# Sharing the fp16 residual split of the expert hidden layer between GpSimd and VectorE in steps without attention, with per-half semaphores, and a new place for the bias product on TensorE

A Trainium2 kernel in raw Bass, reviewed for correctness before it was run.

## The reference

~~~python
import numpy as np
import jax
import jax.numpy as jnp
def _softmax(x, axis=-1):
    return jax.nn.softmax(x, axis=axis)
def _gelu(x):
    return jax.nn.gelu(x, approximate=True)
def _silu(x):
    return jax.nn.silu(x)
def _sigmoid(x):
    return jax.nn.sigmoid(x)
def _layernorm(x, axis=-1, eps=1e-05):
    m = jnp.mean(x, axis=axis, keepdims=True)
    v = jnp.var(x, axis=axis, keepdims=True)
    return (x - m) / jnp.sqrt(v + eps)
def _scatter_add(tgt, idx, src, axis=0):
    return tgt.at[idx].add(src)
def _segment_sum(src, seg, n):
    return jax.ops.segment_sum(src, seg, n)
kernel_name = 'mk_macaron_d1_jaxref_r8_faa847'
def setup_inputs(seed: int=0):
    np.random.seed(seed)
    _w = jnp.asarray
    def _L0_attn_setup():
        import jax, jax.numpy as jnp
        import numpy as np
        NUM_HEADS = 16
        EMBED_DIM = 128
        HEAD_DIM = EMBED_DIM // NUM_HEADS
        def _split_heads(t):
            b, s, _ = t.shape
            return t.reshape(b, s, NUM_HEADS, HEAD_DIM).transpose(0, 2, 1, 3)
        key = jax.random.key(seed)
        ks = jax.random.split(key, 5)
        scale = 1.0 / np.sqrt(EMBED_DIM)
        return {'x': jax.random.normal(ks[0], (2, 256, EMBED_DIM), dtype=jnp.float32), 'q_proj': jax.random.normal(ks[1], (EMBED_DIM, EMBED_DIM), dtype=jnp.float32) * scale, 'k_proj': jax.random.normal(ks[2], (EMBED_DIM, EMBED_DIM), dtype=jnp.float32) * scale, 'v_proj': jax.random.normal(ks[3], (EMBED_DIM, EMBED_DIM), dtype=jnp.float32) * scale, 'out_proj': jax.random.normal(ks[4], (EMBED_DIM, EMBED_DIM), dtype=jnp.float32) * scale}
    _L0_attn_in = _L0_attn_setup()
    def _L0_ffn_setup():
        import jax, jax.numpy as jnp
        import numpy as np
        TOP_K = 2
        N_EXPERTS = 8
        key = jax.random.key(seed)
        k_x, k_g, k_w1, k_w2 = jax.random.split(key, 4)
        B, S, d_in, d_hid, d_out, E = (8, 256, 128, 256, 128, N_EXPERTS)
        s_gate = float(np.sqrt(6.0 / (d_in + E)))
        s_w1 = float(np.sqrt(6.0 / (d_in + d_hid)))
        s_w2 = float(np.sqrt(6.0 / (d_hid + d_out)))
        x = jax.random.normal(k_x, (B, S, d_in), dtype=jnp.float32)
        gate_W = jax.random.uniform(k_g, (d_in, E), jnp.float32, -s_gate, s_gate)
        W1 = jax.random.uniform(k_w1, (E, d_in, d_hid), jnp.float32, -s_w1, s_w1)
        b1 = jnp.zeros((E, d_hid), jnp.float32)
        W2 = jax.random.uniform(k_w2, (E, d_hid, d_out), jnp.float32, -s_w2, s_w2)
        b2 = jnp.zeros((E, d_out), jnp.float32)
        return {'x': x, 'gate_W': gate_W, 'W1': W1, 'b1': b1, 'W2': W2, 'b2': b2}
    _L0_ffn_in = _L0_ffn_setup()
    _d = {'L0_attn_x': _L0_attn_in['x'], 'L0_attn_q_proj': _L0_attn_in['q_proj'], 'L0_attn_k_proj': _L0_attn_in['k_proj'], 'L0_attn_v_proj': _L0_attn_in['v_proj'], 'L0_attn_out_proj': _L0_attn_in['out_proj'], 'L0_ffn_gate_W': _L0_ffn_in['gate_W'], 'L0_ffn_W1': _L0_ffn_in['W1'], 'L0_ffn_b1': _L0_ffn_in['b1'], 'L0_ffn_W2': _L0_ffn_in['W2'], 'L0_ffn_b2': _L0_ffn_in['b2']}
    _x0 = _d['L0_attn_x']
    _d['L0_attn_x'] = jax.random.normal(jax.random.fold_in(jax.random.key(seed), 1), (32, 256, 128), dtype=_x0.dtype)
    del _x0
    return _d
def reference(L0_attn_x, L0_attn_q_proj, L0_attn_k_proj, L0_attn_v_proj, L0_attn_out_proj, L0_ffn_gate_W, L0_ffn_W1, L0_ffn_b1, L0_ffn_W2, L0_ffn_b2):
    def _L0_attn_ref(x, q_proj, k_proj, v_proj, out_proj):
        import jax, jax.numpy as jnp
        import numpy as np
        NUM_HEADS = 16
        EMBED_DIM = 128
        HEAD_DIM = EMBED_DIM // NUM_HEADS
        def _split_heads(t):
            b, s, _ = t.shape
            return t.reshape(b, s, NUM_HEADS, HEAD_DIM).transpose(0, 2, 1, 3)
        q = _split_heads(x @ q_proj)
        k = _split_heads(x @ k_proj)
        v = _split_heads(x @ v_proj)
        scale = 1.0 / np.sqrt(HEAD_DIM).astype(np.float32)
        scores = jnp.einsum('bhid,bhjd->bhij', q, k) * scale
        s = scores.shape[-1]
        causal = jnp.tril(jnp.ones((s, s), dtype=bool))
        scores = jnp.where(causal, scores, jnp.float32(-jnp.inf))
        probs = jax.nn.softmax(scores, axis=-1)
        ctx = jnp.einsum('bhij,bhjd->bhid', probs, v)
        b = ctx.shape[0]
        ctx = ctx.transpose(0, 2, 1, 3).reshape(b, s, EMBED_DIM)
        return ctx @ out_proj
    def _L0_ffn_ref(x, gate_W, W1, b1, W2, b2):
        import jax, jax.numpy as jnp
        import numpy as np
        TOP_K = 2
        N_EXPERTS = 8
        E = W1.shape[0]
        d_in = x.shape[-1]
        d_out = W2.shape[-1]
        x_flat = x.reshape(-1, d_in)
        logits = x_flat @ gate_W
        gates = jax.nn.softmax(logits, axis=-1)
        tk_g, tk_i = jax.lax.top_k(gates, TOP_K)
        tk_g = tk_g / (jnp.sum(tk_g, axis=-1, keepdims=True) + 1e-08)
        cw = jnp.sum(jax.nn.one_hot(tk_i, E, dtype=x.dtype) * tk_g[..., None], axis=1)
        out = x_flat
        for e in range(E):
            h = jax.nn.relu(x_flat @ W1[e] + b1[e])
            out = out + cw[:, e:e + 1] * (h @ W2[e] + b2[e])
        return out.reshape(x.shape[:-1] + (d_out,))
    x = L0_attn_x
    x = x + 0.5 * _L0_ffn_ref(_layernorm(x, axis=-1), L0_ffn_gate_W, L0_ffn_W1, L0_ffn_b1, L0_ffn_W2, L0_ffn_b2)
    x = x + _L0_attn_ref(_layernorm(x, axis=-1), L0_attn_q_proj, L0_attn_k_proj, L0_attn_v_proj, L0_attn_out_proj)
    x = x + 0.5 * _L0_ffn_ref(_layernorm(x, axis=-1), L0_ffn_gate_W, L0_ffn_W1, L0_ffn_b1, L0_ffn_W2, L0_ffn_b2)
    return x
_drawn_inputs = setup_inputs
def setup_inputs(seed=0):
    import zlib
    import numpy as np
    out = dict(_drawn_inputs(seed))
    spreads = {'L0_ffn_b1': (0.0, 0.1), 'L0_ffn_b2': (0.0, 0.1)}
    factors = {}
    for name, (base, spread) in spreads.items():
        noise = np.random.default_rng([zlib.crc32(name.encode()), seed]).standard_normal(out[name].shape)
        drawn = base * np.exp(spread * noise) if base else spread * noise
        out[name] = jnp.asarray(drawn.astype(out[name].dtype))
    for name, factor in factors.items():
        out[name] = (out[name] * factor).astype(out[name].dtype)
    return out
~~~

## The kernel before

This version passed the check below.

Parts that the change does not touch are left out, as marked.

~~~python
import concourse.bass as bass
from concourse import mybir
from contextlib import ExitStack
fp32 = mybir.dt.float32
fp16 = mybir.dt.float16
bf16 = mybir.dt.bfloat16
ALU = mybir.AluOpType
ACT = mybir.ActivationFunctionType
AX = mybir.AxisListType
P = 128
NB, SEQ, D = 32, 256, 128
SB = SEQ // P
NBLK = NB * SB
E, HID = 8, 256
HC = HID // P
TB = 4
TT = TB * P
NT = NBLK // TB
H, HD = 16, 8
NG, NR = 4, 4
SLOT = 3 * HD
EPS = 1e-5
SCALE = 1.0 / float(HD) ** 0.5
WS = 8.0
BIG = -1.0e30
def ds(start, size):
    return bass.ds(start, size)
class Step:
    def __init__(self, b, par, cur, nxt, load, tail=True, here=True, maxima=True, proj=True, settle=False,
                 second=False, first_of_loop=False, opening=0):
        self.b, self.par, self.cur, self.nxt, self.load = b, par, cur, nxt, load
        self.tail, self.here, self.maxima, self.proj, self.settle = tail, here, maxima, proj, settle
        self.second, self.first_of_loop, self.opening = second, first_of_loop, opening
def fixed_steps(i):
    out = []
    for b in (2 * i, 2 * i + 1):
        even = b % 2 == 0
        cur, nxt = (i + 2, i - 1) if even else (i - 1, i + 3)
        out.append(Step(b, b % 2, cur if 0 <= cur < NT else None, nxt if 0 <= nxt < NT else None, not even,
                        tail=1 <= b <= NB, here=0 <= b < NB, maxima=-1 <= b < NB - 1, proj=-2 <= b < NB - 2,
                        settle=b >= NB - 1, second=not even))
    return out
def loop_steps(i):
    return [Step(i * 2, 0, i + 2, i - 1, False, first_of_loop=True),
            Step(i * 2 + 1, 1, i - 1, i + 3, True, second=True)]
def run_all(eng, step):
    none = dict(tail=False, here=False, maxima=False, proj=False)
    step(Step(-4, 0, None, 0, True, opening=1, **none))
    step(Step(-3, 1, 0, 1, True, opening=2, **none))
    for i in range(-1, 1):
        for st in fixed_steps(i):
            step(st)
    with eng.Fori(1, NT - 3) as i:
# ... lines 54 to 58 left out
def build(nc, x_in, q_proj, k_proj, v_proj, out_proj, gate_w, w1_in, b1_in, w2_in, b2_in, out):
# ... lines 60 to 62 left out
    with ctx:
        def sb(name, shape, dt):
            return ctx.enter_context(nc.sbuf_tensor(name, shape, dt))
        def sem(name):
            return ctx.enter_context(nc.semaphore(name))
# ... lines 68 to 73 left out
        w1 = [sb(f"w1_{k}", [P, E * HID], fp16) for k in ("hi", "lo")]
        w2f = sb("w2f", [P, E * HC * D], fp32)
        w2 = [sb(f"w2_{k}", [P, E * HC * D], fp16) for k in ("hi", "lo")]
        b1r = sb("b1r", [E * HC, P], fp32)
        b1 = sb("b1", [P, E * HC], fp32)
        b2f = sb("b2f", [96, D], fp32)
        b2 = sb("b2", [96, D], fp16)
# ... lines 81 to 85 left out
        SLOTS = {"qh": (0, 1), "ql": (2,), "kh": (0, 2), "kl": (1,)}
# ... lines 87 to 100 left out
        cwT = sb("cwT", [96, TT], fp16)
        hf = [sb(f"hf{i}", [P, HC, TT], fp32) for i in range(2)]
        hh = [sb(f"hh{i}", [P, HC, TT], fp16) for i in range(2)]
        hl = [sb(f"hl{i}", [P, HC, TT], fp16) for i in range(2)]
        spare = sb("spare", [P, 4], fp32)
        a_stats = sb("a_stats", [P, SB, 6], fp32)
# ... lines 107 to 116 left out
        mx = sb("mx", [P, SB, NR * NG], fp32)
        marr = sb("marr", [P, SB, NG, NR, 4 * HD], fp16)
        pt = [sb(f"pt{i}", [P, 3, 512], fp32) for i in range(2)]
        cT = sb("cT", [P, SEQ], fp32)
        rden = sb("rden", [P, SB, NG], fp32)
        cn = sb("cn", [P, SB, D], fp32)
        cnT = sb("cnT", [P, SEQ], fp32)
        ps = [ctx.enter_context(nc.psum_tensor(f"bank{i}", [P, 512], fp32)) for i in range(8)]
        b_z, b_y, b_ring, b_s, b_pv = ps[0:2], ps[2], ps[3:5], ps[5:7], ps[7]
        s_xin = sem("x_loaded")
        s_store = sem("x_final")
        s_out = sem("x_stored")
        s_var = sem("var")
        s_rstd = sem("rstd")
        s_xn = sem("xn")
        s_xTh = sem("xTh")
        s_shift = sem("shift")
        s_exp = sem("exp")
        s_cw = sem("cw")
        s_z = sem("z")
        s_hf = sem("hf")
        s_h = sem("h")
        s_y = sem("y")
        s_acc = sem("acc")
        s_avar = sem("a_var")
        s_arstd = sem("a_rstd")
        s_axn = sem("a_xn")
        s_ring_a = sem("ring_a")
        s_ring_d = sem("ring_d")
        s_free = [sem(f"free{i}") for i in range(2)]
        s_qkh = sem("qkh")
        s_marr = sem("marr")
        s_s = sem("s")
        s_e = sem("e")
        s_p = sem("p")
        s_pv = sem("pv")
        s_cT = sem("cT")
        s_ct = sem("ct")
        s_cn = sem("cn")
        s_dve = sem("dve")
        s_x = sem("x")
        s_norm = sem("norm")
# ... lines 159 to 166 left out
        with nc.Block() as block:
# ... lines 168 to 183 left out
            @block.gpsimd
            def _(pool):
                nc.gpsimd.memset(ident[:], 0.0)
                nc.gpsimd.memset(mask[:], 0.0).then_inc(s_izero, 1)
                nc.gpsimd.memset(neg_half[:], -0.5)
                for e in range(E):
                    nc.gpsimd.memset(order[:, :, e], float(E - e))
                pool.wait_ge(s_izero, 1)
                nc.gpsimd.affine_select(out=ident[:], in_=ident[:], compare_op=ALU.not_equal, fill=1.0, base=0,
                                        pattern=[[-1, P]], channel_multiplier=1).then_inc(s_ident, 1)
# ... lines 194 to 196 left out
            def _(pe):
                pe.wait_ge(s_ident, 1)
                pe.wait_ge(w_in[2], 80)
                nc.tensor.transpose(ps[0][:, 0:E * HC], b1r[:], ident[0:E * HC, 0:E * HC]).then_inc(s_b1, 1)
            @block.scalar
            def _(act):
# ... lines 203 to 205 left out
            def _(dve):
# ... lines 207 to 229 left out
                dve.wait_ge(s_b1, 1)
                nc.vector.tensor_scalar(b1[:], ps[0][:, 0:E * HC], WS, None, ALU.mult)
                nc.vector.tensor_scalar(b2[:], b2f[:], WS * WS, None, ALU.mult).then_inc(s_own, 1)
                dve.wait_ge(s_own, 1)
                nc.vector.scalar_tensor_tensor(out=b2[64:96, :], in0=b2f[64:96, :], scalar=WS * WS,
                                               in1=b2[64:96, :], op0=ALU.mult, op1=ALU.subtract)
        with nc.Block() as block:
            @block.sync
            def _(sp):
                with sp.Fori(1, NT) as t:
                    sp.wait_ge(s_xin, t * 16)
                    sp.dma_start(x[:, ds(t * TT, TT)].rearrange("p (k d) -> p k d", d=D),
                                 xin_v[:, ds(t * TB, TB), :]).then_inc(s_xin, 16)
                sp.wait_ge(s_store, 1)
                sp.sem_inc(s_store, -1)
                with sp.Fori(0, NT) as t:
                    sp.wait_ge(s_store, 1)
                    sp.sem_inc(s_store, -1)
                    sp.dma_start(out_v[:, ds(t * TB, TB), :],
                                 x[:, ds(t * TT, TT)].rearrange("p (k d) -> p k d", d=D)).then_inc(s_out, 16)
                sp.wait_ge(s_out, NT * 16)
            @block.tensor
            def _(pe):
                def first_product(par, e):
                    for c in range(HC):
                        pe.wait_ge(s_h, 1)
                        pe.sem_inc(s_h, -1)
                        w = slice(e * HID + c * P, e * HID + (c + 1) * P)
                        nc.tensor.matmul(b_z[c][:, :], w1[0][:, w], xTh[par][:], start=True, stop=False)
                        nc.tensor.matmul(b_z[c][:, :], w1[0][:, w], xTl[par][:], start=False, stop=False)
                        nc.tensor.matmul(b_z[c][:, :], w1[1][:, w], xTh[par][:],
                                         start=False, stop=True).then_inc(s_z, 1)
                def second_product(e, followed, final):
                    if not followed:
                        pe.wait_ge(s_h, HC)
                    pe.wait_ge(s_acc, 1)
                    pe.sem_inc(s_acc, -1)
                    if final:
                        pe.sem_inc(s_store, 1)
                    for j in range(TB):
                        o, t = b_y[:, j * P:(j + 1) * P], slice(j * P, (j + 1) * P)
                        for c in range(HC):
                            w = slice((e * HC + c) * D, (e * HC + c + 1) * D)
                            nc.tensor.matmul(o, hh[e % 2][:, c, t], w2[0][:, w], start=(c == 0), stop=False)
                            nc.tensor.matmul(o, hh[e % 2][:, c, t], w2[1][:, w], start=False, stop=False)
                            last = nc.tensor.matmul(o, hl[e % 2][:, c, t], w2[0][:, w],
                                                    start=False, stop=(c == HC - 1))
                    last.then_inc(s_y, 1)
                def blocks(bank, n=SB):
                    return [b_ring[bank][:, j * P:(j + 1) * P] for j in range(n)]
                def f_tr():
                    pe.wait_ge(s_xn, 1)
                    pe.sem_inc(s_xn, -1)
                    pe.wait_ge(s_free[1], 1)
                    pe.sem_inc(s_free[1], -1)
# ... lines 285 to 294 left out
                def f_cwT():
# ... lines 296 to 303 left out
                    last.then_inc(s_ring_a, 1)
                def f_bias():
                    pe.wait_ge(s_free[1], 1)
                    pe.sem_inc(s_free[1], -1)
# ... lines 308 to 342 left out
                def a_max(par, r, part, bank):
# ... lines 344 to 346 left out
                    o = b_ring[bank]
                    for n, g in enumerate(range(NG) if part == 0 else (2 * part - 2, 2 * part - 1)):
                        if part == 0:
                            nc.tensor.matmul(o[:, n * P:(n + 1) * P], qs[par][rows, g, 0:P], ks[par][rows, g, 0:P],
                                             start=True, stop=False, tile_position=(32 * r, 0),
                                             skip_group_check=True)
                        else:
                            nc.tensor.matmul(o[:, n * SEQ:(n + 1) * SEQ], qs[par][rows, g, P:SEQ],
                                             ks[par][rows, g, :], start=True, stop=False,
                                             tile_position=(32 * r, 0), skip_group_check=True)
                    if part == 0:
                        o, m = o[:, :], mask[:].rearrange("p i k -> p (i k)")
                    else:
                        o, m = o[:, :].rearrange("p (i k) -> p i k", k=SEQ)[:, :, P:SEQ], mask[:, 0:2, :]
                    nc.tensor.matmul(o, ident_b[:], m, start=False, stop=True,
                                     skip_group_check=True).then_inc(s_ring_d, 1)
                def a_m(u):
                    if u == 0:
                        pe.wait_ge(s_marr, 1)
# ... lines 366 to 374 left out
                def a_scores(par, r, part):
# ... lines 376 to 378 left out
                    bank = b_s[(3 * r + part) % 2]
                    for n, g in enumerate(range(NG) if part == 2 else (2 * part, 2 * part + 1)):
                        if part == 2:
                            last = nc.tensor.matmul(bank[:, n * P:(n + 1) * P], ks[par][rows, g, P:SEQ],
                                                    qs[par][rows, g, P:SEQ], start=True, stop=True,
                                                    tile_position=(32 * r, 0))
                        else:
                            last = nc.tensor.matmul(bank[:, n * SEQ:(n + 1) * SEQ], ks[par][rows, g, 0:P],
                                                    qs[par][rows, g, :], start=True, stop=True,
# ... lines 388 to 409 left out
                def a_tail_a():
                    pe.wait_ge(s_cn, 1)
                    pe.wait_ge(s_free[1], 1)
                    pe.sem_inc(s_free[1], -1)
                    for j, o in enumerate(blocks(1)):
                        last = nc.tensor.transpose(o, cn[:, j, :], ident[:])
                    last.then_inc(s_ring_a, 1)
                def a_tail_b():
                    pe.wait_ge(s_free[1], 1)
                    pe.sem_inc(s_free[1], -1)
                    for j, o in enumerate(blocks(1)):
                        last = nc.tensor.matmul(o, cnT[:, j * P:(j + 1) * P], wo[:], start=True, stop=True)
                    last.then_inc(s_ring_d, 1)
                def ahead(st, s):
                    if s == 0 and st.here and st.settle:
                        for k in range(2):
                            pe.wait_ge(s_free[k], 1)
                    if s % 2 == 0 and st.here:
                        a_scores(st.par, s // 2, 0)
                        a_scores(st.par, s // 2, 1)
                def between(st, s):
                    m, other = st.maxima, 1 - st.par
                    if s % 2 == 0 and (st.here if s else st.tail):
                        a_ct()
                    if s == 0:
                        if m:
                            a_max(other, 0, 2, 0)
                    if s == 1:
                        if m:
                            a_max(other, 0, 1, 0)
                        if st.tail:
                            a_tail_b()
                    if s == 2:
                        if m:
                            a_max(other, 1, 2, 0)
                        if st.proj:
                            a_tr()
                    if s == 3:
                        if m:
                            a_max(other, 2, 2, 0)
                        if st.proj:
                            a_qk()
                    if s == 4:
                        if m:
                            a_max(other, 3, 1, 0)
                        if st.nxt is not None:
                            f_logit()
                    if s == 5 and st.cur is not None:
                        f_cwT()
                    if s == 6 and m:
                        a_m(1)
                    if s == 7 and st.proj:
                        a_stack(2)
                        a_stack(3)
                def behind(st, s):
                    par, m, other = st.par, st.maxima, 1 - st.par
                    if s % 2 == 0 and st.here:
                        a_scores(par, s // 2, 2)
                    if s % 2 == 1 and st.here:
                        a_pv(par, s // 2)
                    if s == 3 and st.nxt is not None:
                        f_tr()
                    if s == 0:
                        if m:
                            a_max(other, 0, 0, 0)
                        if st.tail:
                            a_tail_a()
                    if s in (1, 2) and m:
                        a_max(other, s, 0, 0)
                        a_max(other, s, 1, 1)
                    if s == 3 and m:
                        a_max(other, 3, 0, 0)
                    if s == 4 and m:
                        a_max(other, 3, 2, 0)
                    if s == 5:
                        if m:
                            a_m(0)
                        if st.cur is not None:
                            f_bias()
                    if s == 6 and st.proj:
                        a_stack(0)
                        a_stack(1)
                    if s == 7 and st.proj:
                        a_v()
                state = {"second": False}
                def step(st):
                    for s in range(E):
                        ahead(st, s)
                        if st.cur is not None and s < E - 1:
                            first_product(st.par, s + 1)
                        if s == E - 1 and st.opening == 1:
                            pe.wait_ge(s_wl[0], 1)
                        if s == 0 and st.opening == 2:
                            pe.wait_ge(s_wl[1], 1)
                            pe.wait_ge(w_in[3], 64)
                        if st.nxt is not None and s == E - 1:
                            first_product(1 - st.par, 0)
                        between(st, s)
                        if st.cur is not None:
                            second_product(s, s < E - 1 or st.nxt is not None,
                                           s == 0 and (state["second"] or st.first_of_loop))
                            state["second"] = s == E - 1 and st.second
                        behind(st, s)
                run_all(pe, step)
                pe.wait_ge(s_acc, 1)
                pe.sem_inc(s_acc, -1)
                pe.sem_inc(s_store, 1)
            @block.scalar
            def _(act):
                def relu(par, e):
                    for c in range(HC):
                        act.wait_ge(s_z, 1)
                        act.sem_inc(s_z, -1)
                        b = b1[:, e * HC + c:e * HC + c + 1]
                        nc.scalar.activation(hh[par][:, c, :], b_z[c][:, :], ACT.Relu, bias=b)
                        nc.scalar.activation(hf[par][:, c, :], b_z[c][:, :], ACT.Relu, bias=b).then_inc(s_hf, 1)
                def exp(r, part):
                    act.wait_ge(s_s, 1)
                    act.sem_inc(s_s, -1)
                    nc.scalar.activation(pt[r % 2][:, part, :], b_s[(3 * r + part) % 2][:, :], ACT.Exp,
                                         scale=SCALE).then_inc(s_e, 1)
                def contexts():
                    act.wait_ge(s_pv, 1)
                    act.sem_inc(s_pv, -1)
                    nc.scalar.copy(cT[:], b_pv[:, 0:SEQ]).then_inc(s_cT, 1)
                def stack(par, u):
                    act.wait_ge(s_ring_a, 1)
                    act.sem_inc(s_ring_a, -1)
                    bank, half = 1 - u % 2, u // 2
                    if u % 2 == 0:
                        nc.scalar.copy(qs[par][:, 2 * half:2 * half + 2, :].rearrange("p g t -> p (g t)"),
                                       b_ring[bank][:, :]).then_inc(s_free[bank], 1)
                    else:
                        nc.scalar.activation(ks[par][:, 2 * half:2 * half + 2, :].rearrange("p g t -> p (g t)"),
                                             b_ring[bank][:, :], ACT.Identity,
                                             bias=kones[:, 0:1]).then_inc(s_free[bank], 1)
                def step(st):
                    for s in range(E):
                        if s % 2 == 0 and (st.here if s else st.tail):
                            contexts()
                        if s % 2 == 0 and st.here:
                            exp(s // 2, 0)
                        if st.cur is not None and s < E - 1:
                            relu((s + 1) % 2, s + 1)
                        if st.nxt is not None and s == E - 1:
                            relu(0, 0)
                        if s % 2 == 0 and st.here:
                            exp(s // 2, 1)
                        if s == 2 and st.proj:
# ... lines 559 to 561 left out
                        if s == 3 and st.proj:
                            act.wait_ge(s_ring_a, 1)
                            act.sem_inc(s_ring_a, -1)
                            nc.scalar.copy(qkh[:].rearrange("p a t -> p (a t)"), b_ring[1][:, :]).then_inc(s_qkh, 1)
                        if s == 5 and st.cur is not None:
                            act.wait_ge(s_ring_a, 1)
                            act.sem_inc(s_ring_a, -1)
                            nc.scalar.copy(cwT[:], b_ring[1][0:96, :]).then_inc(s_free[1], 1)
                        if s == 7 and st.proj:
                            stack(st.par, 2)
                            stack(st.par, 3)
                        if s % 2 == 0 and st.here:
                            exp(s // 2, 2)
                        if s == 0 and st.tail:
                            act.wait_ge(s_ring_a, 1)
                            act.sem_inc(s_ring_a, -1)
                            nc.scalar.copy(cnT[:], b_ring[1][:, 0:SEQ]).then_inc(s_free[1], 1)
                        if s == 3 and st.nxt is not None:
                            act.wait_ge(s_ring_a, 1)
                            act.sem_inc(s_ring_a, -1)
                            nc.scalar.copy(xT[:], b_ring[1][:, :])
                            nc.scalar.copy(xTh[1 - st.par][:], b_ring[1][:, :]).then_inc(s_xTh, 1)
                        if s == 3 and st.opening == 1:
                            act.wait_ge(w_in[1], 16)
                            nc.scalar.activation(w2[0][:], w2f[:], ACT.Copy, scale=WS).then_inc(s_wh[1], 1)
                        if s == 4 and st.nxt is not None:
                            act.wait_ge(s_shift, 1)
                            act.sem_inc(s_shift, -1)
# ... lines 590 to 603 left out
            def _(dve):
# ... lines 605 to 608 left out
                    for j in range(n):
                        last = nc.vector.bn_stats(st_[:, j, :], x[:, ds(base + j * P, P)])
                    last.then_inc(s, 1)
                def norm_aggr(n, st_, mv_, s):
                    dve.wait_ge(s, 1)
                    dve.sem_inc(s, -1)
                    for j in range(n):
                        last = nc.vector.bn_aggr(mv_[:, j, :], st_[:, j, :])
                    last.then_inc(s, 1)
                def norm_var(mv_, veps_, s, s_out_):
                    dve.wait_ge(s, 1)
                    dve.sem_inc(s, -1)
                    nc.vector.tensor_scalar_add(veps_[:], mv_[:, :, 1], EPS).then_inc(s_out_, 1)
                def norm_apply(base, n, mv_, rstd_, out_, s_in, s):
                    dve.wait_ge(s_in, 1)
                    dve.sem_inc(s_in, -1)
                    for j in range(n):
                        last = nc.vector.tensor_scalar(out_[:, j, :], x[:, ds(base + j * P, P)], mv_[:, j, 0:1],
                                                       rstd_[:, j:j + 1], ALU.subtract, ALU.mult)
                    last.then_inc(s, 1)
                def weigh(t, par, e):
                    dve.wait_ge(s_y, 1)
                    dve.sem_inc(s_y, -1)
                    dve.wait_ge(s_x, 1)
                    dve.sem_inc(s_x, -1)
                    for j in range(TB):
                        xs = x[:, ds(t * TT + j * P, P)]
                        last = nc.vector.scalar_tensor_tensor(out=xs, in0=b_y[:, j * P:(j + 1) * P],
                                                              scalar=cw[par][:, j, e:e + 1], in1=xs,
                                                              op0=ALU.mult, op1=ALU.add)
                    last.then_inc(s_acc, 1)
                    mark()
                S, W = small, wide
                def row(i):
                    return S[:, i, :]
                def over(i):
                    return S[:, i, :].unsqueeze(2).to_broadcast([P, TB, E])
                LG = b_ring[1][:, 0:TB * E].rearrange("p (j e) -> p j e", e=E)
                def gate_max():
                    dve.wait_ge(s_ring_d, 1)
                    dve.sem_inc(s_ring_d, -1)
                    nc.vector.reduce_max(row(0), LG, AX.X).then_inc(s_gate, 1)
                def gate_shift():
                    dve.wait_ge(s_gate, 1)
                    dve.sem_inc(s_gate, -1)
                    nc.vector.tensor_tensor(W[:, 0], LG, over(0), ALU.subtract).then_inc(s_shift, 1)
                    nc.vector.memset(spare[:, 3:4], 0.0).then_inc(s_free[1], 1)
                def gate_sum():
# ... lines 657 to 700 left out
                def gate_parts(par):
# ... lines 702 to 704 left out
                    nc.vector.tensor_copy(cw3[:, :, 2, 0:E], half[:])
                    nc.vector.tensor_scalar(cw[par][:], half[:], 1.0 / (WS * WS), None,
                                            ALU.mult).then_inc(s_gate, 1)
                def gate_low():
                    dve.wait_ge(s_gate, 1)
                    dve.sem_inc(s_gate, -1)
                    nc.vector.tensor_tensor(cw3[:, :, 1, 0:E], half[:], cw3[:, :, 0, 0:E],
                                            ALU.subtract).then_inc(s_cw, 1)
                def f_init(t):
                    dve.wait_ge(s_x, 1)
                    dve.sem_inc(s_x, -1)
                    xs = x[:, ds(t * TT, TT)]
                    nc.vector.scalar_tensor_tensor(out=xs, in0=xn[:].rearrange("p j d -> p (j d)"), scalar=0.5,
                                                   in1=xs, op0=ALU.mult, op1=ALU.add).then_inc(s_x, 1)
                def f_bias(t):
                    dve.wait_ge(s_ring_d, 1)
                    dve.sem_inc(s_ring_d, -1)
# ... lines 722 to 727 left out
                def a_max(r, part, bank):
                    dve.wait_ge(s_ring_d, 1)
                    dve.sem_inc(s_ring_d, -1)
                    if part == 0:
                        o = mx[:, 0, NG * r:NG * r + NG]
                        s = b_ring[bank][:, :].rearrange("p (i k) -> p i k", k=P)
                    else:
                        o = mx[:, 1, NG * r + 2 * part - 2:NG * r + 2 * part]
                        s = b_ring[bank][:, :].rearrange("p (i k) -> p i k", k=SEQ)
                    nc.vector.reduce_max(o, s, AX.X).then_inc(s_free[bank], 1)
                def a_marr():
# ... lines 739 to 741 left out
                    for j in range(SB):
                        last = nc.vector.tensor_scalar(marr[:, j, :, :, SLOT],
                                                       mx[:, j, :].rearrange("p (r g) -> p g r", g=NG),
                                                       -1.0, None, ALU.mult)
                    last.then_inc(s_marr, 1)
                def a_m(par, u):
                    dve.wait_ge(s_ring_d, 1)
                    dve.sem_inc(s_ring_d, -1)
                    q = qs[par][:, 2 * u:2 * u + 2, :].rearrange("p g t -> p (g t)")
                    nc.vector.tensor_tensor(q, q, b_ring[u][:, :], ALU.add).then_inc(s_free[u], 1)
                CT = b_pv[:, SEQ:2 * SEQ].rearrange("p (j g c) -> p j g c", j=SB, g=NG)
# ... lines 753 to 760 left out
                                            CT[:, :, :, 0:HD], rden[:].unsqueeze(3).to_broadcast([P, SB, NG, HD]),
                                            ALU.mult).then_inc(s_cn, 1)
                def a_residual(b):
                    dve.wait_ge(s_ring_d, 1)
                    dve.sem_inc(s_ring_d, -1)
                    dve.wait_ge(s_x, 1)
                    dve.sem_inc(s_x, -1)
                    xs = x[:, ds(b * SEQ, SEQ)]
                    nc.vector.tensor_tensor(xs, b_ring[1][:, 0:SEQ], xs, ALU.add).then_inc(s_free[1], 1)
                    mark()
                def split_w(n):
                    dve.wait_ge(s_wh[n], 1)
                    w, wf = ((w1, w1f), (w2, w2f))[n]
                    nc.vector.scalar_tensor_tensor(out=w[1][:], in0=wf[:], scalar=WS, in1=w[0][:],
                                                   op0=ALU.mult, op1=ALU.subtract).then_inc(s_wl[n], 1)
                def step(st):
                    m, f = st.maxima, st.nxt is not None
                    new = 1 - st.par
                    def weigh_(s):
                        if st.cur is not None:
                            weigh(st.cur, st.par, s)
                    if st.tail:
                        a_inverse()
                    if m:
                        a_max(0, 2, 0)
                    if st.tail:
                        a_divide(3)
                    weigh_(0)
                    if m:
                        a_max(0, 0, 0)
                    if st.proj:
                        norm_stats((st.b + 2) * SEQ, SB, a_stats, s_anorm)
                        norm_aggr(SB, a_stats, a_mv, s_anorm)
                        norm_var(a_mv, a_veps, s_anorm, s_avar)
                    if m:
                        a_max(0, 1, 0)
                    if st.tail:
                        a_residual(st.b - 1)
                    if st.proj:
                        norm_apply((st.b + 2) * SEQ, SB, a_mv, a_rstd, a_xn, s_arstd, s_axn)
                    weigh_(1)
# ... lines 802 to 804 left out
                    if f:
# ... lines 806 to 810 left out
                        norm_stats(st.nxt * TT, TB, stats, s_norm)
                    if st.here:
                        a_inverse()
                    if m:
                        a_max(1, 2, 0)
                    if f:
                        norm_aggr(TB, stats, mv, s_norm)
                    if st.here:
                        a_divide(0)
                    if f:
# ... lines 821 to 831 left out
                    if st.proj:
                        dve.wait_ge(s_qkh, 1)
                        dve.sem_inc(s_qkh, -1)
                        nc.vector.tensor_tensor(qkl[:].rearrange("p a t -> p (a t)"), b_ring[1][:, :],
                                                qkh[:].rearrange("p a t -> p (a t)"),
                                                ALU.subtract).then_inc(s_free[1], 1)
                    weigh_(3)
                    if m:
                        a_max(3, 0, 0)
                    if f:
                        dve.wait_ge(s_xTh, 1)
                        dve.sem_inc(s_xTh, -1)
                        nc.vector.tensor_tensor(xTl[new][:], xT[:], xTh[new][:], ALU.subtract).then_inc(s_free[1], 1)
                    if st.here:
                        a_inverse()
                    if m:
                        a_max(3, 1, 0)
                    if st.here:
                        a_divide(1)
                    if f:
# ... lines 852 to 869 left out
                    if m:
                        a_m(new, 0)
                    if f:
                        ranks(3, 4)
                    if st.cur is not None:
                        f_bias(st.cur)
                    if f:
                        largest(4, 4)
                    if st.here:
                        a_inverse()
                    if m:
                        a_m(new, 1)
                    if st.here:
                        a_divide(2)
                    weigh_(6)
# ... lines 885 to 889 left out
                        ranks(7, 8)
                        largest(8, 6)
                        equals(8, 6, 9)
                        gate_total()
                        gate_keep()
                        gate_half()
                        gate_parts(new)
                        gate_low()
                    weigh_(7)
                    if f:
                        f_init(st.nxt)
                for s in s_free + [s_acc, s_cn, s_x]:
                    dve.sem_inc(s, 1)
                run_all(dve, step)
            @block.gpsimd
            def _(pool):
                def rsqrt(s_in, out_, in_, n, s):
                    pool.wait_ge(s_in, 1)
                    pool.sem_inc(s_in, -1)
                    nc.gpsimd.tensor_tensor(out_[:], in_[:], neg_half[:, 0:n], ALU.pow).then_inc(s, 1)
                def split_h(par):
                    for c in range(HC):
                        pool.wait_ge(s_hf, 1)
                        pool.sem_inc(s_hf, -1)
                        nc.gpsimd.tensor_tensor(hl[par][:, c, :], hf[par][:, c, :], hh[par][:, c, :],
                                                ALU.subtract).then_inc(s_h, 1)
                def causal(r, part):
                    pool.wait_ge(s_e, 1)
                    pool.sem_inc(s_e, -1)
                    n, w = (4, P) if part == 2 else (2, SEQ)
                    v = pt[r % 2][:, part, :].rearrange("p (i q) -> p i q", q=w)[:, :, 0:P]
                    nc.gpsimd.affine_select(out=v, in_=v, compare_op=ALU.is_ge, fill=0.0, base=0,
                                            pattern=[[0, n], [1, P]], channel_multiplier=-1).then_inc(s_p, 1)
                def step(st):
                    for s in range(E):
                        if s % 2 == 0 and st.here:
                            causal(s // 2, 0)
                        if st.cur is not None and s < E - 1:
                            split_h((s + 1) % 2)
                        if st.nxt is not None and s == E - 1:
                            split_h(0)
                        if s == 2 and st.nxt is not None:
                            rsqrt(s_var, rstd, veps, TB, s_rstd)
                        if s % 2 == 0 and st.here:
                            causal(s // 2, 1)
                            causal(s // 2, 2)
                        if s == 0 and st.proj:
                            rsqrt(s_avar, a_rstd, a_veps, SB, s_arstd)
                pool.sem_inc(s_h, HC)
                pool.sem_inc(s_p, 2)
                run_all(pool, step)
_INS = ['L0_attn_x', 'L0_attn_q_proj', 'L0_attn_k_proj', 'L0_attn_v_proj', 'L0_attn_out_proj', 'L0_ffn_gate_W',
        'L0_ffn_W1', 'L0_ffn_b1', 'L0_ffn_W2', 'L0_ffn_b2']
_OUTS = [((32, 256, 128), 'float32')]
def kernel(**inputs):
    import numpy as _np
    import concourse.bacc as _bacc
    from concourse import mybir as _mybir
    from concourse.bass_utils import run_bass_kernel_spmd as _run
    nc = _bacc.Bacc("TRN2", target_bir_lowering=False, num_devices=1)
    arrays, args = {}, []
    for name in _INS:
        a = _np.ascontiguousarray(inputs[name])
        arrays[f"in_{name}_dram"] = a
        args.append(nc.dram_tensor(f"in_{name}_dram", a.shape, _mybir.dt.from_np(a.dtype), kind="ExternalInput").ap())
    for i, (shape, dtype) in enumerate(_OUTS):
        dt = _mybir.dt.from_np(_np.dtype(dtype))
        args.append(nc.dram_tensor(f"out_{i}_dram", shape, dt, kind="ExternalOutput").ap())
    build(nc, *args)
# ... lines 959 to 961 left out
~~~

## The change

In steps that run expert work but no attention scores or maxima, GpSimd's `hl = hf - hh` subtraction paces the expert pipeline while VectorE has time to spare. The change marks such steps `alone` and gives half 1 of that subtraction to VectorE, just before each `weigh`, while GpSimd keeps half 0. `s_hf` and `s_h` become one semaphore per half, so that each half can be handed over separately. On TensorE, `f_bias` moves from the end of slot 5 to slot 6, behind the first two score products, so that ScalarE's exponentials get their input sooner.

~~~diff
--- before.py
+++ after.py
@@ -29,8 +29,9 @@
     def __init__(self, b, par, cur, nxt, load, tail=True, here=True, maxima=True, proj=True, settle=False,
                  second=False, first_of_loop=False, opening=0):
         self.b, self.par, self.cur, self.nxt, self.load = b, par, cur, nxt, load
         self.tail, self.here, self.maxima, self.proj, self.settle = tail, here, maxima, proj, settle
+        self.alone = not (here or maxima)
         self.second, self.first_of_loop, self.opening = second, first_of_loop, opening
 def fixed_steps(i):
     out = []
     for b in (2 * i, 2 * i + 1):
@@ -133,10 +134,10 @@
         s_shift = sem("shift")
         s_exp = sem("exp")
         s_cw = sem("cw")
         s_z = sem("z")
-        s_hf = sem("hf")
-        s_h = sem("h")
+        s_hf = [sem(f"hf{c}") for c in range(HC)]
+        s_h = [sem(f"h{c}") for c in range(HC)]
         s_y = sem("y")
         s_acc = sem("acc")
         s_avar = sem("a_var")
         s_arstd = sem("a_rstd")
@@ -251,18 +252,19 @@
             @block.tensor
             def _(pe):
                 def first_product(par, e):
                     for c in range(HC):
-                        pe.wait_ge(s_h, 1)
-                        pe.sem_inc(s_h, -1)
+                        pe.wait_ge(s_h[c], 1)
+                        pe.sem_inc(s_h[c], -1)
                         w = slice(e * HID + c * P, e * HID + (c + 1) * P)
                         nc.tensor.matmul(b_z[c][:, :], w1[0][:, w], xTh[par][:], start=True, stop=False)
                         nc.tensor.matmul(b_z[c][:, :], w1[0][:, w], xTl[par][:], start=False, stop=False)
                         nc.tensor.matmul(b_z[c][:, :], w1[1][:, w], xTh[par][:],
                                          start=False, stop=True).then_inc(s_z, 1)
                 def second_product(e, followed, final):
                     if not followed:
-                        pe.wait_ge(s_h, HC)
+                        for c in range(HC):
+                            pe.wait_ge(s_h[c], 1)
                     pe.wait_ge(s_acc, 1)
                     pe.sem_inc(s_acc, -1)
                     if final:
                         pe.sem_inc(s_store, 1)
@@ -426,8 +428,10 @@
                             pe.wait_ge(s_free[k], 1)
                     if s % 2 == 0 and st.here:
                         a_scores(st.par, s // 2, 0)
                         a_scores(st.par, s // 2, 1)
+                    if s == 6 and st.cur is not None:
+                        f_bias()
                 def between(st, s):
                     m, other = st.maxima, 1 - st.par
                     if s % 2 == 0 and (st.here if s else st.tail):
                         a_ct()
@@ -480,13 +484,10 @@
                     if s == 3 and m:
                         a_max(other, 3, 0, 0)
                     if s == 4 and m:
                         a_max(other, 3, 2, 0)
-                    if s == 5:
-                        if m:
-                            a_m(0)
-                        if st.cur is not None:
-                            f_bias()
+                    if s == 5 and m:
+                        a_m(0)
                     if s == 6 and st.proj:
                         a_stack(0)
                         a_stack(1)
                     if s == 7 and st.proj:
@@ -521,9 +522,9 @@
                         act.wait_ge(s_z, 1)
                         act.sem_inc(s_z, -1)
                         b = b1[:, e * HC + c:e * HC + c + 1]
                         nc.scalar.activation(hh[par][:, c, :], b_z[c][:, :], ACT.Relu, bias=b)
-                        nc.scalar.activation(hf[par][:, c, :], b_z[c][:, :], ACT.Relu, bias=b).then_inc(s_hf, 1)
+                        nc.scalar.activation(hf[par][:, c, :], b_z[c][:, :], ACT.Relu, bias=b).then_inc(s_hf[c], 1)
                 def exp(r, part):
                     act.wait_ge(s_s, 1)
                     act.sem_inc(s_s, -1)
                     nc.scalar.activation(pt[r % 2][:, part, :], b_s[(3 * r + part) % 2][:, :], ACT.Exp,
@@ -625,8 +626,13 @@
                     for j in range(n):
                         last = nc.vector.tensor_scalar(out_[:, j, :], x[:, ds(base + j * P, P)], mv_[:, j, 0:1],
                                                        rstd_[:, j:j + 1], ALU.subtract, ALU.mult)
                     last.then_inc(s, 1)
+                def split_h(par):
+                    dve.wait_ge(s_hf[1], 1)
+                    dve.sem_inc(s_hf[1], -1)
+                    nc.vector.tensor_tensor(hl[par][:, 1, :], hf[par][:, 1, :], hh[par][:, 1, :],
+                                            ALU.subtract).then_inc(s_h[1], 1)
                 def weigh(t, par, e):
                     dve.wait_ge(s_y, 1)
                     dve.sem_inc(s_y, -1)
                     dve.wait_ge(s_x, 1)
@@ -777,8 +783,10 @@
                     m, f = st.maxima, st.nxt is not None
                     new = 1 - st.par
                     def weigh_(s):
                         if st.cur is not None:
+                            if st.alone and s < E - 1:
+                                split_h((s + 1) % 2)
                             weigh(st.cur, st.par, s)
                     if st.tail:
                         a_inverse()
                     if m:
@@ -906,14 +914,14 @@
                 def rsqrt(s_in, out_, in_, n, s):
                     pool.wait_ge(s_in, 1)
                     pool.sem_inc(s_in, -1)
                     nc.gpsimd.tensor_tensor(out_[:], in_[:], neg_half[:, 0:n], ALU.pow).then_inc(s, 1)
-                def split_h(par):
-                    for c in range(HC):
-                        pool.wait_ge(s_hf, 1)
-                        pool.sem_inc(s_hf, -1)
+                def split_h(par, halves):
+                    for c in halves:
+                        pool.wait_ge(s_hf[c], 1)
+                        pool.sem_inc(s_hf[c], -1)
                         nc.gpsimd.tensor_tensor(hl[par][:, c, :], hf[par][:, c, :], hh[par][:, c, :],
-                                                ALU.subtract).then_inc(s_h, 1)
+                                                ALU.subtract).then_inc(s_h[c], 1)
                 def causal(r, part):
                     pool.wait_ge(s_e, 1)
                     pool.sem_inc(s_e, -1)
                     n, w = (4, P) if part == 2 else (2, SEQ)
@@ -924,19 +932,20 @@
                     for s in range(E):
                         if s % 2 == 0 and st.here:
                             causal(s // 2, 0)
                         if st.cur is not None and s < E - 1:
-                            split_h((s + 1) % 2)
+                            split_h((s + 1) % 2, (0,) if st.alone else (0, 1))
                         if st.nxt is not None and s == E - 1:
-                            split_h(0)
+                            split_h(0, (0, 1))
                         if s == 2 and st.nxt is not None:
                             rsqrt(s_var, rstd, veps, TB, s_rstd)
                         if s % 2 == 0 and st.here:
                             causal(s // 2, 1)
                             causal(s // 2, 2)
                         if s == 0 and st.proj:
                             rsqrt(s_avar, a_rstd, a_veps, SB, s_arstd)
-                pool.sem_inc(s_h, HC)
+                for c in range(HC):
+                    pool.sem_inc(s_h[c], 1)
                 pool.sem_inc(s_p, 2)
                 run_all(pool, step)
 _INS = ['L0_attn_x', 'L0_attn_q_proj', 'L0_attn_k_proj', 'L0_attn_v_proj', 'L0_attn_out_proj', 'L0_ffn_gate_W',
         'L0_ffn_W1', 'L0_ffn_b1', 'L0_ffn_W2', 'L0_ffn_b2']
~~~

## The check

The check is the build for the chip, then a run in the instruction-level simulator with its race detector on. The run must end, and the outputs must be finite and agree with the reference within bounds. The ways it can end:

A. it passes
B. a data race: two accesses to the same memory (SBUF, PSUM or DRAM) that nothing orders, a PSUM bank conflict among them
C. a semaphore race: a wait that different increments can meet, or an increment or clear that is not ordered with a wait and can change what the wait sees
D. deadlock or hang: instructions wait on each other for ever, whether the build finds the cycle, the simulator stops, or the run times out
E. NaN or inf turns up in an output or on the way
F. wrong values: finite, but they differ from the reference by more than the check allows
G. a read of memory that was never written or still holds another tile's data, or an access out of bounds
H. the build refuses the kernel: no space, an operand or instruction that the hardware rules do not allow, or a check of the builder such as low-precision accumulation
I. the chip stops the program with an error

## The review, before the run

**Which steps change.** `alone = not (here or maxima)` holds for b = -4, -3, -2, 32 and 33. Of these, b = -3 (cur 0, nxt 1), b = -2 (cur 1) and b = 33 (cur 15) have a `cur`. In each, VectorE does seven half-1 splits and GpSimd seven half-0 splits. The slot 7 split of `nxt`'s expert 0 stays on GpSimd with `(0, 1)`. Increments and decrements of `s_hf[c]` and `s_h[c]` balance.

**`s_h[1]`: two producers, one consumer. Safe.** A split of expert e+1 follows `relu`, which follows `first_product(e+1)` for that half. TensorE has by then done `pe.sem_inc(s_h[c], -1)`. At most one token exists, whichever engine adds it.

**`s_hf[1]`: one producer, two consumers. Least trusted.** ScalarE adds every token. VectorE and GpSimd both run `wait_ge(s_hf[1], 1)` and then `sem_inc(-1)`. Before the change only GpSimd waited on `s_hf`, so its own program order separated the tokens. Each handover now needs the old consumer's decrement ordered before the new consumer's wait.

- **-4 to -3.** Slot 7 of step -4 runs `relu(0, 0)`, whose half-1 token is meant for GpSimd's `split_h(0, (0, 1))`. GpSimd takes it only after it has issued its half-0 subtract. VectorE finishes `gate_low` and `f_init`. With no tail, maxima or projection in step -3, it goes straight to `split_h(1)` and waits for the same value of 1. Nothing in VectorE's path depends on GpSimd's split. `weigh(0)` does, through `s_y`, but `split_h` runs before it. Expert 0's token can therefore satisfy the wait meant for expert 1. VectorE would then read `hf[1][:, 1, :]` before ScalarE has written it.
- **-3 to -2 and 32 to 33.** Same pattern, GpSimd to VectorE.
- **Inside -3, slots 6 to 7.** VectorE owns expert 7's token, and GpSimd owns the token of the next tile's expert 0. GpSimd reaches its `s_hf[1]` wait after `s_hf[0]` of expert 0. That follows `first_product` half 0, which waits only for `s_h[0]`. The TensorE chain before it needs `weigh(5)`, and VectorE's `split_h` of expert 7 comes after `weigh(5)`. VectorE's decrement is therefore not ordered before GpSimd's wait.
- **-2 to -1.** Safe: `second_product(7, ...)` is not followed and waits for both `s_h[c]` before later products are issued.

Likely timing favours the right order. At the -4 to -3 handover, VectorE probably still has gate work and `f_init` left when the token appears. The margin is about a microsecond and no semaphore enforces it, so a detector that checks orderings should object even if the values come out right.

**Data buffers, given the intended tokens.**
- `hl[par]` half 1: VectorE overwrites it after the previous `weigh`, whose `s_y` wait covers the last `second_product` reading that buffer. Safe.
- `hf` and `b_z` reuse: the next `first_product` of that half waits for `s_h[c]`. Safe.
- `second_product` reads both halves after both `s_h[c]` waits. Safe.

**New cycles.** `weigh_(s)` now also needs `relu(s+1)`. Its product precedes `second_product(s)`, which `weigh(s)` already needed. ScalarE's slot 4 `s_shift` wait must be served before `weigh_(5)`. It is, because `f_cwT` needs `gate_shift`'s `s_free[1]` before `second_product(5)`. No cycle found.

**`f_bias` move.** Ring order stays `f_cwT`, `a_m(0)`, `f_bias`, `a_m(1)`, matching VectorE. The scores now ahead of it use `b_s`, not the ring. Their tokens should be present already, since `a_pv(2)` in slot 5 needs the same masked tiles. Safe.

**Operands and numerics.** The VectorE subtract has the same shapes, dtypes and rounding as GpSimd's. It adds two semaphores and no SBUF.

Chances: A 16%, B 8%, C 66%, D 3%, E 2%, F 2%, G 2%, H 1%, I 0%.
Forecast: C.

## The result

The version failed with a semaphore race.

~~~text
SemaphoreRace: DVE (I-7448) waits for semaphore $112 hf1 >= 1 but is not ordered after Pool (I-10237) (decremented it to 0), which can make it false again after Activation (I-5875) (incremented it to 1) met it: on hardware the wait may pass before that, after it, or never.
~~~

## The repair

A later version passed the same check. Against the failing version:

~~~diff
--- before.py
+++ after.py
@@ -130,18 +130,19 @@
         s_var = sem("var")
         s_rstd = sem("rstd")
         s_xn = sem("xn")
         s_xTh = sem("xTh")
         s_shift = sem("shift")
         s_exp = sem("exp")
         s_cw = sem("cw")
         s_z = sem("z")
         s_hf = [sem(f"hf{c}") for c in range(HC)]
+        s_hfd = sem("hfd")
         s_h = [sem(f"h{c}") for c in range(HC)]
         s_y = sem("y")
         s_acc = sem("acc")
         s_avar = sem("a_var")
         s_arstd = sem("a_rstd")
         s_axn = sem("a_xn")
         s_ring_a = sem("ring_a")
         s_ring_d = sem("ring_d")
         s_free = [sem(f"free{i}") for i in range(2)]
@@ -511,25 +512,25 @@
                                            s == 0 and (state["second"] or st.first_of_loop))
                             state["second"] = s == E - 1 and st.second
                         behind(st, s)
                 run_all(pe, step)
                 pe.wait_ge(s_acc, 1)
                 pe.sem_inc(s_acc, -1)
                 pe.sem_inc(s_store, 1)
             @block.scalar
             def _(act):
-                def relu(par, e):
+                def relu(par, e, done):
                     for c in range(HC):
                         act.wait_ge(s_z, 1)
                         act.sem_inc(s_z, -1)
                         b = b1[:, e * HC + c:e * HC + c + 1]
                         nc.scalar.activation(hh[par][:, c, :], b_z[c][:, :], ACT.Relu, bias=b)
-                        nc.scalar.activation(hf[par][:, c, :], b_z[c][:, :], ACT.Relu, bias=b).then_inc(s_hf[c], 1)
+                        nc.scalar.activation(hf[par][:, c, :], b_z[c][:, :], ACT.Relu, bias=b).then_inc(done[c], 1)
                 def exp(r, part):
                     act.wait_ge(s_s, 1)
                     act.sem_inc(s_s, -1)
                     nc.scalar.activation(pt[r % 2][:, part, :], b_s[(3 * r + part) % 2][:, :], ACT.Exp,
                                          scale=SCALE).then_inc(s_e, 1)
                 def contexts():
                     act.wait_ge(s_pv, 1)
                     act.sem_inc(s_pv, -1)
                     nc.scalar.copy(cT[:], b_pv[:, 0:SEQ]).then_inc(s_cT, 1)
@@ -545,21 +546,21 @@
                                              b_ring[bank][:, :], ACT.Identity,
                                              bias=kones[:, 0:1]).then_inc(s_free[bank], 1)
                 def step(st):
                     for s in range(E):
                         if s % 2 == 0 and (st.here if s else st.tail):
                             contexts()
                         if s % 2 == 0 and st.here:
                             exp(s // 2, 0)
                         if st.cur is not None and s < E - 1:
-                            relu((s + 1) % 2, s + 1)
+                            relu((s + 1) % 2, s + 1, (s_hf[0], s_hfd) if st.alone else s_hf)
                         if st.nxt is not None and s == E - 1:
-                            relu(0, 0)
+                            relu(0, 0, s_hf)
                         if s % 2 == 0 and st.here:
                             exp(s // 2, 1)
                         if s == 2 and st.proj:
                             act.wait_ge(s_ring_a, 1)
                             act.sem_inc(s_ring_a, -1)
                             nc.scalar.copy(a_xT[:], b_ring[1][:, 0:SEQ]).then_inc(s_free[1], 1)
                         if s == 3 and st.proj:
                             act.wait_ge(s_ring_a, 1)
                             act.sem_inc(s_ring_a, -1)
@@ -622,20 +623,20 @@
                     nc.vector.tensor_scalar_add(veps_[:], mv_[:, :, 1], EPS).then_inc(s_out_, 1)
                 def norm_apply(base, n, mv_, rstd_, out_, s_in, s):
                     dve.wait_ge(s_in, 1)
                     dve.sem_inc(s_in, -1)
                     for j in range(n):
                         last = nc.vector.tensor_scalar(out_[:, j, :], x[:, ds(base + j * P, P)], mv_[:, j, 0:1],
                                                        rstd_[:, j:j + 1], ALU.subtract, ALU.mult)
                     last.then_inc(s, 1)
                 def split_h(par):
-                    dve.wait_ge(s_hf[1], 1)
-                    dve.sem_inc(s_hf[1], -1)
+                    dve.wait_ge(s_hfd, 1)
+                    dve.sem_inc(s_hfd, -1)
                     nc.vector.tensor_tensor(hl[par][:, 1, :], hf[par][:, 1, :], hh[par][:, 1, :],
                                             ALU.subtract).then_inc(s_h[1], 1)
                 def weigh(t, par, e):
                     dve.wait_ge(s_y, 1)
                     dve.sem_inc(s_y, -1)
                     dve.wait_ge(s_x, 1)
                     dve.sem_inc(s_x, -1)
                     for j in range(TB):
                         xs = x[:, ds(t * TT + j * P, P)]
~~~

## Which parts matter

Each of these was run through the same check:

- only the part of the repair at lines 139 to 139 (from `s_h = [sem(f"h{c}") for c in range(HC)]`) of the failing version: failed with a semaphore race, as before
- the repair without its part at lines 526 to 526 (from `nc.scalar.activation(hf[par][:, c, :], b_z[c][:, :], ACT.Relu, bias=b)`) of the failing version: deadlocked ("DeadlockException: Deadlock detected! / simulate(): machine quiescent with 5 timeline(s) still parked — deadlock: /   core 0 I-10246: parked on SemWait { wait: SyncWait { sync_type: semaphore, id: 111, ant_name: Some("hf0"), wait_mode: sem_ge_imm, wait_value: Some(1), wait_reg: None }, receive_overhead_ns: 8 }")
- the repair without its part at lines 631 to 632 (from `dve.wait_ge(s_hf[1], 1)`) of the failing version: deadlocked ("DeadlockException: Deadlock detected! / simulate(): machine quiescent with 5 timeline(s) still parked — deadlock: /   core 0 I-10246: parked on SemWait { wait: SyncWait { sync_type: semaphore, id: 111, ant_name: Some("hf0"), wait_mode: sem_ge_imm, wait_value: Some(1), wait_reg: None }, receive_overhead_ns: 8 }")

## Why

**The fault.** In a step marked `alone`, half 1 of the split moves to VectorE, which runs `dve.wait_ge(s_hf[1], 1)` and then `dve.sem_inc(s_hf[1], -1)`. GpSimd still takes half 1 at slot 7 through `split_h(0, (0, 1))`, waiting on the same `s_hf[1]` for the same value. ScalarE supplies every token through `.then_inc(s_hf[c], 1)`. So one semaphore has one producer and two consumers, and a token does not say whose it is.

**Order of events at the first handover.**
1. In slot 7 of step b = -4, ScalarE runs `relu(0, 0)` and raises `s_hf[1]` from 0 to 1. This token is meant for GpSimd.
2. GpSimd first does half 0, then waits on `s_hf[1]`, lowers it to 0 and subtracts half 1.
3. VectorE ends step -4 with `f_init(st.nxt)`. In step -3, `tail`, `maxima` and `proj` are false, so its next instruction is the wait in `split_h`. Nothing in the code printed on that path waits for GpSimd's half 1.
4. The VectorE wait is meant for expert 1's token. That token comes only after `first_product(par, 1)` has consumed the `s_h[1]` that follows GpSimd's decrement. But expert 0's token satisfies the wait equally well.

This is the message: VectorE's wait can be met by the Activation increment, and Pool's decrement, not ordered before the wait, can make it false again.

The later waits of step -3 are not exposed to that token. `weigh(0)` waits on `s_y`, and `second_product(0)` follows the `first_product` that consumed GpSimd's `s_h[1]`.

The message prints no trip. In the run without the `relu` increment part, nothing raises `s_hfd`, so VectorE must park at its first split, in step -3. Pool parks there at I-10246. Pool's only half-1 decrement before that point in its program is the one in step -4, and I-10237 lies just below. Comparing numbers across two builds makes this an inference, though a strong one.

**The repair.** Four pieces work together:
- `s_hfd` is added.
- `relu` takes `done` and increments `done[c]`.
- The `alone` calls pass `(s_hf[0], s_hfd)`, while slot 7 passes `s_hf`.
- VectorE waits on and lowers `s_hfd`.

`s_hf[1]` is then consumed by GpSimd alone and `s_hfd` by VectorE alone. Each consumer's own program order, with the `s_h[1]` handshake, separates successive tokens. This is a cure. VectorE's wait can now be met only by the ReLU that wrote the data it reads. The two GpSimd-to-VectorE handovers at -3 to -2 and 32 to 33, and the reverse one inside step -3, go the same way.

**What the runs decide.** Declaring the semaphore alone leaves the race. Without `.then_inc(done[c], 1)`, `s_hfd` is never raised and VectorE waits for ever. Without the VectorE lines, the half-1 tokens of slots 0 to 6 of `alone` steps go to `s_hfd` while VectorE waits on `s_hf[1]`. So producer and consumer must change together. The signature and call sites of `relu` were not removed separately (not run). The move of `f_bias` and the per-half `s_h` are untouched by the repair and have no part in the fault.

**Not settled.** The failing run stopped at one report, so the other handovers are read from the code. In the run without the VectorE lines, VectorE's wait was apparently never met. That suggests GpSimd took the first token first in simulated time.

## On a chip

It could do harm: the skill's overview page says engines run independently and are ordered only by semaphores, so an early VectorE could pass on expert 0's token, read `hf[1][:, 1, :]` before ScalarE writes it, and post a false `s_h[1]`. By the code, that could give wrong residuals or leave the counts wrong for GpSimd. Whether chip timing would ever hit the window is not shown.

## The review in hindsight

The review was right, in both letter and place. The deciding step was to ask, for "`s_hf[1]`: one producer, two consumers", whether the old consumer's decrement is ordered before the new consumer's wait. It then walked VectorE from `f_init` straight to `split_h` in step -3. It also kept ordering apart from timing: "Likely timing favours the right order", yet "no semaphore enforces it". The deadlock of the run without the VectorE lines fits that timing guess, since VectorE's wait there seems never to have been met by the early token.

Treating `s_h[1]` separately was also sound. It has two producers, but `first_product` consumes each token before the next `relu` can lead to another, and the repair leaves that semaphore alone. No real flaw shows. The further handovers it lists follow from the code, but the single tool message does not confirm them one by one.

## What to carry to other kernels

When work signalled by a counting semaphore is moved to another engine for only some steps, list every engine that waits on and lowers that semaphore. At each handover, find what orders the old consumer's decrement before the new consumer's wait; if nothing does, the earlier token can satisfy the later wait. Giving each consumer its own semaphore cured it here, but the producer's increment and the consumer's wait must switch under the same condition. In the runs above, switching only one of them deadlocked.
